# A change to a kernel

A Trainium2 kernel in raw Bass. Each change is traced through the code before it is run; then its result is given, and at the end why.

## The inputs

From the reference program:

~~~python
kernel_name = 'mk_early_fusion_d1_tok_img1024_r4_e9d396'
~~~

The reference program's inputs, by name, type and shape:

~~~text
x: float32 [4, 64, 64, 3]
txt: float32 [4, 128, 256]
L0_tok_kernel: float32 [2, 256]
L0_tok_bias: float32 [256]
L0_attn_Wqkv: float32 [256, 768]
L0_attn_bqkv: float32 [768]
L0_attn_Wout: float32 [256, 256]
L0_attn_bout: float32 [256]
L0_ffn_expert_weights: float32 [2048, 2]
L0_ffn_expert_indices: int32 [2048, 2]
L0_ffn_w1_A: float32 [512, 256]
L0_ffn_w1_B: float32 [512, 1024]
L0_ffn_w2_A: float32 [512, 1024]
L0_ffn_w2_B: float32 [512, 256]
~~~

## The kernel

This version passes the check below. Parts that the changes do not touch are left out, as marked.

~~~python
import math
from contextlib import ExitStack
import numpy as np
import concourse.bass as bass
from concourse import mybir
F32 = mybir.dt.float32
BF16 = mybir.dt.bfloat16
ALU = mybir.AluOpType
ACT = mybir.ActivationFunctionType
AX = mybir.AxisListType
ds = bass.ds
P = 128
NB = 4
NG = 4096
NX = 128
NT = NG // P
TILES = NT + 1
CH = NG // 512
D = 256
# ... lines 20 to 23 left out
STEPS = 16
# ... lines 25 to 40 left out
for _name, _n in (("ident", 128), ("trig", 32), ("mask8", 8), ("sel3", 128), ("sel1", 128), ("e3", 4),
# ... lines 42 to 45 left out
def constants():
    c = np.zeros((P, NCONST), np.float32)
# ... lines 48 to 50 left out
    part("ident")[:] = np.eye(P, dtype=np.float32)
    theta = np.linspace(0.0, 2.0 * np.pi, STEPS, dtype=np.float32).astype(np.float64)
    part("trig")[:, 0:16] = np.cos(theta)
    part("trig")[:, 16:32] = np.sin(theta)
    for ch in range(P):
        part("mask8")[ch, ch // DH] = 1.0
    for n in (1, 2, 3):
        for col in B_COLS[n]:
            part("sel3")[0, col] = 1.0
            part("sel3")[1, col + 1] = 1.0
    for col in A_COLS[1]:
        part("sel3")[2, col + 3] = 1.0
        part("sel1")[0, col + 3] = 1.0
# ... lines 64 to 81 left out
    part("iota8")[:] = np.arange(E, dtype=np.float32)
    member = np.zeros((P, TILES, LM), np.float32)
    for n in range(TILES):
        for p in range(P):
            token = NG + p if n == NT else (n // 16) * 2048 + p * 16 + n % 16
            member[p, n, token // GROUP] = 1.0 / GROUP
    return c, member.reshape(P, TILES * LM)
def build(nc, x, txt, tok_kernel, tok_bias, wqkv, bqkv, wout, bout, ew, ei, w1a_t, w1b, w2a_t, w2b,
          consts, member, out):
    ctx = ExitStack()
    with ctx:
# ... lines 93 to 99 left out
        arena = sb("arena", [P, 18432])
        taken = [0]
        def view(shape, dt=F32):
            n = int(np.prod(shape[1:]))
# ... lines 104 to 115 left out
        def con(name):
            a, b = LAYOUT[name]
            return sb_const[:, a:b]
        ident = con("ident")
# ... lines 120 to 132 left out
        bout_all = sb("bout_all", [P, D])
        kt4 = sb("kt4", [P, 2, 4])
        prod = sb("prod", [P, 2, 6])
        gram = sb("gram", [P, 6])
# ... lines 137 to 141 left out
        xb = sb("xb", [P, NT, 3])
        ang = [view([P, NT, STEPS]) for _ in range(2)]
        rnd = [view([P, NT, STEPS]) for _ in range(2)]
        sin_a = view([P, NT, STEPS])
        abs_a = view([P, NT, STEPS])
        re = view([P, NT, STEPS])
        im = view([P, NT, STEPS])
        tre = view([P, 4, NT, 8])
        st = sb("st", [P, 4, NT])
        reim = sb("reim", [P, NT, 2])
        sd = sb("sd", [P, NT])
        rstd = sb("rstd", [P, NT])
        cf = sb("cf", [P, TILES, 32])
        ce = sb("ce", [P, NT, 4])
        tc = view([P, TILES, P], BF16)
        coef_t = sb("coef_t", [P, TILES * P], BF16)
        tx = sb("tx", [P, D])
        txr = sb("txr", [P, D])
# ... lines 160 to 203 left out
        assert taken[0] == 18432
# ... lines 205 to 220 left out
        s_w = sem("s_w")
        s_zero = sem("s_zero")
        s_xin = sem("s_xin")
        s_txin = sem("s_txin")
        pool_step = sem("pool_step")
# ... lines 226 to 232 stand in the diff
            s3_pe s3_exp pv3_pe cfw_ready c3_sb o3_ps w3_ready z_ps z_ready
            s1m_pe s1m_used m1t_ps m1t_sb s1_pe p1_ready ud_pe u_ready d_ready dt_ps dt_used rd_ready rdb_ready
            rdt_ps o_ready out_ps out_ready out_stored0 out_stored1
            f_zero f_in f_x f_e f_we f_wet_ps f_wet f_var f_sd f_xn f_xnt_ps f_xnt f_l0 f_mid f_wx_ps f_wx f_l1 f_gelu
            f_l2 f_y2 f_out_ps f_out f_stored""".split()}
        C9 = CH + 1
# ... lines 239 to 243 left out
        def first(v):
            return isinstance(v, int) and v == 0
# ... lines 246 to 250 left out
        def score_units():
            return [(p, d) for p in range(PAIRS) for d in range(CH // 2)] + [(None, CH // 2)]
        def pinv_steps():
            steps = [("init", 0)] + [(s, k) for k in range(ITERS) for s in ("square", "poly", "next")]
            units = score_units()
            plan = []
            for s, k in steps:
                for half in range(2):
                    plan.append((s, k, half, units[:1]))
# ... lines 260 to 272 stand in the diff
            def load_text(b):
                if not first(b):
                    sp.wait_ge(S["tx_used"], b)
                sp.dma_start(tx[:, :], txt[ds(b, 1), :, :].rearrange("o p n -> p (o n)")).then_inc(s_txin, 16)
            load_points(0)
            sp.dma_start(wq[:, :, :], wqkv.rearrange("(k p) n -> p k n", p=P)).then_inc(s_w, 16)
            sp.dma_start(bq[:, :], bqkv).then_inc(s_w, 16)
            sp.dma_start(kb[0:2, :], tok_kernel).then_inc(s_w, 16)
            sp.dma_start(kb[2:3, :], tok_bias).then_inc(s_w, 16)
            sp.dma_start(bo[:, :], bout).then_inc(s_w, 16)
            sp.dma_start(wo[:, :, :], wout.rearrange("(k p) n -> p k n", p=P)).then_inc(s_w, 16)
            sp.dma_start(sb_member[:, :, :], member.rearrange("p (n j) -> p n j", n=TILES)).then_inc(s_w, 16)
            load_text(0)
            def store_path(b, k):
                sp.wait_ge(S["out_ready"], past(2 * (C9 * b + k) + 2))
                rows = out[ds(b, 1), 2048 * (k // 4):2048 * (k // 4) + 2048, :].rearrange(
                    "o (p n) c -> p (o n) c", n=16)
                sp.dma_start(rows[:, 4 * (k % 4):4 * (k % 4) + 4, :], out_sb[:, k % 2, :, :]).then_inc(
                    S[f"out_stored{k % 2}"], 16)
            def stores(b):
                for k in range(CH):
                    store_path(b, k)
                sp.wait_ge(S["out_ready"], past(2 * (C9 * b + CH) + 2))
                sp.dma_start(out[ds(b, 1), NG:NG + NX, :].rearrange("o p c -> p (o c)"),
                             out_sb[:, 0, 0, :]).then_inc(S["out_stored0"], 16)
            with sp.Fori(0, NB - 1) as b:
# ... lines 299 to 301 left out
            sp.wait_ge(S["z_ready"], NB)
            for half in range(2):
                w1b_v = w1b.rearrange("(e r) f -> r e f", e=E)
                sp.dma_start(w1b_z[64 * half:64 * half + 64, half:E:2, :], w1b_v[:, half:E:2, :]).then_inc(S["f_in"], 16)
            sp.dma_start(w1a_s, w1a_t.rearrange("(k p) n -> p k n", p=P)).then_inc(S["f_in"], 16)
            sp.dma_start(w2a_s, w2a_t.rearrange("(k p) n -> p k n", p=P)).then_inc(S["f_in"], 16)
            sp.dma_start(w2b_s, w2b.rearrange("(k p) n -> p k n", p=P)).then_inc(S["f_in"], 16)
            sp.dma_start(ew_s[:, :, :], ew.rearrange("p (n k) -> p n k", k=2)).then_inc(S["f_e"], 16)
            sp.dma_start(ei_s[:, :, :], ei.rearrange("p (n k) -> p n k", k=2)).then_inc(S["f_e"], 16)
            sp.wait_ge(S["out_stored0"], past(16 * 5))
            sp.wait_ge(S["out_stored1"], past(16 * 4))
            ffn_rows = out[0:1, 0:FFN_T, :].rearrange("o (p n) c -> p (o n) c", n=FT)
            sp.dma_start(x1, ffn_rows).then_inc(S["f_x"], 16)
            stores(NB - 1)
            sp.wait_ge(S["out_stored0"], past(16 * 5 * NB))
            sp.wait_ge(S["out_stored1"], past(16 * 4 * NB))
            with sp.Fori(0, FT // 4) as c:
                sp.wait_ge(S["f_out"], 2 * c + 2)
                sp.dma_start(ffn_rows[:, ds(4 * c, 4), :], out_sb[:, 0, :, :]).then_inc(S["f_stored"], 16)
# ... lines 321 to 328 stand in the diff
                pool.memset(t, 0.0).then_inc(s_zero, 1)
            pool.memset(eps_col[:, :], EPS).then_inc(s_zero, 1)
            pool.memset(halfpi[:, :], math.pi / 2).then_inc(s_zero, 1)
            pool.memset(ones_row[:, :], 1.0).then_inc(s_zero, 1)
            pool.memset(mean_w[:, :], 1.0 / D).then_inc(s_zero, 1)
# ... lines 334 to 396 stand in the diff
                pool.wait_ge(S["rd_ready"], c + 1)
                pool.wait_ge(S["rdt_ps"], past(2 * c))
                waiting()
                pool.tensor_scalar(rd_all[:, :, :, :],
                                   rd[:, :, :].rearrange("p n (h o) -> p n h o", o=1).to_broadcast([P, 4, H, DH]),
                                   1.0, 0.0, ALU.mult, ALU.add).then_inc(S["rdb_ready"], 1)
            def batch(b, last):
                if not last:
                    tokens(b + 1)
                if last:
                    pool.wait_ge(S["z_ready"], NB)
                    for half in range(2):
                        pool.memset(w1b_z[64 - 64 * half:128 - 64 * half, half:E:2, :], 0.0).then_inc(S["f_zero"], 1)
                        pool.wait_ge(S["f_zero"], half + 1)
# ... lines 411 to 424 stand in the diff
                act.activation(abs_a[:, :, :], ang[0][:, :, :], ACT.Abs, scale=0.5).then_inc(S["sin_ready"], 1)
# ... lines 426 to 432 stand in the diff
                act.activation(sd[:, :], st[:, 3, :], ACT.Sqrt, bias=eps_col[:, :]).then_inc(S["sd_ready"], 1)
                act.wait_ge(S["txvar_ready"], b + 1)
                act.activation(txsd[:, 0:1], txmv[:, 1:2], ACT.Sqrt, bias=eps_col[:, :]).then_inc(S["sd_ready"], 1)
            def setup_sequence(b):
                for i in range(5):
                    act.wait_ge(S["coef_ps"], C9 * b + 2 * i + 1)
                    w = 512 if i < 4 else P
                    act.activation(coef_t[:, 1024 * i:1024 * i + w], psb(0)[:, 0:w], ACT.Copy).then_inc(
                        S["coef_act"], 1)
                act.wait_ge(S["qkx_ps"], b + 1)
                act.activation(qkv_x[:, 0:512], ps[:, 3, :], ACT.Copy).then_inc(S["qkx_sb"], 1)
                act.activation(qkv_x[:, 512:768], ps[:, 4, 0:256], ACT.Copy).then_inc(S["qkx_sb"], 1)
                for i, (g, bank, half) in enumerate(G_ORDER):
                    act.wait_ge(S["g_ps"], 4 * b + i + 1)
                    for r in (slice(0, 32), slice(64, 128)):
                        ins = act.activation(g[r, 512 * half:512 * half + 512], ps[r, bank, :], ACT.Copy)
                    ins.then_inc(S["g_first"], 1)
                    if i == 0:
                        act.wait_ge(S["s2_sub"], b + 1)
                        act.activation(s2[:, :, :], s2[:, :, :], ACT.Exp).then_inc(S["s2_exp"], 1)
                for i in range(2):
                    act.wait_ge(S["xt_ps"], 2 * b + i + 1)
                    act.activation(xt[:, 4 * i:4 * i + 4, :], ps[:, i, :].rearrange("p (n c) -> p n c", n=4),
                                   ACT.Copy).then_inc(S["xt_sb"], 1)
            def pseudo_inverse(b):
# ... lines 458 to 479 left out
                assert done[0] == PI_ACT and pe[0] == PI_PE
# ... lines 481 to 484 left out
            def landmark_probs(b):
                if not first(b):
# ... lines 487 to 494 left out
                with act.Fori(1, CH) as k:
                    more(k)
                act.wait_ge(S["pv3_pe"], 17 * b + 15)
                exp3(b, NT, 0)
            def group(b, k, g, pp, w):
                c = C9 * b + k
                if pp == 0:
                    if first(k):
                        act.wait_ge(S["o3_ps"], b + 1)
                    elif not first(c):
# ... lines 505 to 507 left out
            def u_copy(b, k, g, par, w):
                c = C9 * b + k
                act.wait_ge(S["ud_pe"], past(2 * c + g + 1))
                act.activation(u_sb[:, par, g, 0:w], ps[:, 4, 0:w], ACT.Copy).then_inc(S["u_ready"], 1)
            def out_copy(b, kp, par):
                cp = C9 * b + kp
                act.wait_ge(S["out_ps"], past(2 * cp + 2))
                act.activation(out_sb[:, par, 2:4, :], ps[:, 6, :].rearrange("p (n c) -> p n c", n=2),
                               ACT.Copy).then_inc(S["out_ready"], 1)
            def chunk(b, k, par, w, before):
                for pp in range(4):
                    group(b, k, 0, pp, w)
                group(b, k, 1, 0, w)
                u_copy(b, k, 0, par, w)
                if before:
                    out_copy(b, k - 2, par)
                for pp in range(1, 4):
                    group(b, k, 1, pp, w)
                u_copy(b, k, 1, par, w)
            def batch(b, last):
                setup_sequence(b)
                if not last:
# ... lines 530 to 532 left out
                if not last:
                    deviations(b + 1)
                chunk(b, 0, 0, 512, False)
                chunk(b, 1, 1, 512, False)
                with act.Fori(1, CH // 2 - 1) as i:
                    chunk(b, 2 * i, 0, 512, True)
                    chunk(b, 2 * i + 1, 1, 512, True)
                chunk(b, CH - 2, 0, 512, True)
                chunk(b, CH - 1, 1, 512, True)
                chunk(b, CH, 0, P, True)
                out_copy(b, CH - 1, 1)
# ... lines 544 to 546 left out
            with act.Fori(0, NB - 1) as b:
                batch(b, False)
            batch(NB - 1, True)
# ... lines 550 to 555 left out
                        for e in range(2):
                            act.wait_ge(S["f_l1"], 2 * u + e + 1)
                            act.activation(hid[:, e, f % 2, :], ps[:, 2 * (f % 2) + e, :], ACT.Gelu).then_inc(
                                S["f_gelu"], 1)
        @block.vector
# ... lines 561 to 567 stand in the diff
            def split(dst, src, width):
                r = split_r[64:128, 0:width]
                dve.tensor_copy(dst[0:32], src[0:32])
                step(dve.tensor_copy(dst[64:128], src[64:128]))
                return lower_parts(dst, src, width)
            def lower_parts(dst, src, width):
                r = split_r[64:128, 0:width]
                step(dve.tensor_tensor(r, src[64:128], dst[64:128], ALU.subtract))
                step(dve.tensor_copy(dst[64:128], r))
                return dve.tensor_tensor(dst[96:128], split_r[96:128, 0:width], dst[96:128], ALU.subtract)
            def split_g(b, i):
                g, bank, half = G_ORDER[i]
                dve.wait_ge(S["g_first"], 4 * b + i + 1)
                if i:
                    dve.wait_ge(S["g_ready"], 4 * b + i)
                lower_parts(g[:, 512 * half:512 * half + 512], ps[:, bank, :], 512).then_inc(S["g_ready"], 1)
# ... lines 584 to 589 stand in the diff
            dve.tensor_copy(g1[32:64, :], con("negind")[32:64])
            dve.tensor_scalar(id7[:, :], ident, 7.0, None, ALU.mult)
            dve.tensor_scalar(id13[:, :], ident, 13.0, None, ALU.mult)
            dve.tensor_scalar(wq[:, :, 0:D], wq[:, :, 0:D], DH ** -0.5, None, ALU.mult)
            dve.tensor_scalar(bq[:, 0:D], bq[:, 0:D], DH ** -0.5, None, ALU.mult)
            step(dve.tensor_reduce(ksum[:, 0:1], kb[:, :], AX.X, ALU.add))
            step(dve.tensor_scalar(ksum[:, 1:2], ksum[:, 0:1], 1.0 / D, None, ALU.mult))
            dve.tensor_scalar(kbc[:, :], kb[:, :], ksum[:, 1:2], None, ALU.subtract).then_inc(S["kbc_ready"], 1)
            dve.wait_ge(S["kt_ps"], 1)
            step(dve.tensor_copy(kt4[:, :, 0:3], ps[:, 0, 0:8].rearrange("p (k c) -> p k c", k=2)[:, :, 0:3]))
            dve.tensor_tensor(prod[:, :, 0:3], kt4[:, :, 0:3], kt4[:, :, 0:3], ALU.mult)
            dve.tensor_tensor(prod[:, :, 3:5], kt4[:, :, 0:2], kt4[:, :, 1:3], ALU.mult)
            dve.tensor_tensor(prod[:, :, 5:6], kt4[:, :, 0:1], kt4[:, :, 2:3], ALU.mult).then_inc(S["kt4_ready"], 1)
            dve.wait_ge(S["gram_ps"], 1)
            dve.tensor_copy(gram[:, 0:3], ps[:, 1, 0:3])
            dve.tensor_scalar(gram[:, 3:6], ps[:, 1, 3:6], 2.0, None, ALU.mult).then_inc(S["gram_sb"], 1)
# ... lines 606 to 609 left out
            for n in (1, 2, 3):
                for col in A_COLS[n]:
                    dve.tensor_copy(mt[:, :, col:col + 4], ps[:, 4, 0:16].rearrange("p (n c) -> p n c", n=4))
            dve.wait_ge(S["v4_ps"], 1)
            for half in range(2):
                dve.tensor_copy(v4x[:, 4 * half:4 * half + 4, 0:32],
                                ps[:, 5, 128 * half:128 * half + 128].rearrange("p (n c) -> p n c", n=4))
                dve.tensor_copy(v4x[:, 4 * half:4 * half + 4, 32:33],
                                con("col32")[:, half:half + 1].rearrange("p (a b) -> p a b", a=1).to_broadcast([P, 4, 1]))
            dve.wait_ge(S["bout_ps"], 1)
# ... lines 620 to 657 stand in the diff
                    S["txnt_sb"], 1)
                for i in range(4):
                    dve.wait_ge(S["coef_ps"], C9 * b + 2 * i + 2)
                    dve.tensor_copy(coef_t[:, 1024 * i + 512:1024 * i + 1024], psb(1)[:, 0:512]).then_inc(
                        S["coef_dve"], 1)
                dve.wait_ge(S["lm_ps"], b + 1)
                dve.tensor_copy(lm_c[:, :], ps[0:4, 6, 0:LM]).then_inc(S["lm_sb"], 1)
                dve.wait_ge(S["qkxt_ps"], b + 1)
                dve.tensor_copy(qk_xt[:, :, :], ps[:, 5, :].rearrange("p (n c) -> p n c", n=4)).then_inc(
# ... lines 667 to 669 left out
                mask = con("mask8").rearrange("p (h o) -> p h o", o=1).to_broadcast([P, 8, LM])
                for t, part in ((kl_bd, 2), (ql_bd, 0)):
                    for half in range(2):
                        ins = dve.tensor_tensor(t[:, half, :, :], qkl[:, part + half, :, :].to_broadcast([P, 8, LM]),
                                                mask, ALU.mult)
# ... lines 675 to 681 left out
                dve.tensor_tensor(s2[:, :, :], s2_ps,
                                  s2m[:, 0, :].rearrange("p (n o) -> p n o", o=1).to_broadcast([P, PAIRS, LM]),
                                  ALU.subtract).then_inc(S["s2_sub"], 1)
                split_g(b, 0)
                dve.wait_ge(S["s2_exp"], b + 1)
                step(dve.tensor_reduce(s2m[:, 0, :], s2[:, :, :], AX.X, ALU.add))
                step(dve.reciprocal(s2m[:, 1, :], s2m[:, 0, :]))
                for i in range(2):
                    r = slice(64 * i, 64 * i + 64)
                    ins = dve.tensor_tensor(
                        xbd[r, :, 64 * i:64 * i + 64], s2[r, :, :],
                        s2m[r, 1, :].rearrange("p (n o) -> p n o", o=1).to_broadcast([64, PAIRS, LM]), ALU.mult)
# ... lines 694 to 696 left out
            def pseudo_inverse(b):
                pe, act_n, units = [0, 0], [0, 0], [0]
                for s, k, half, fill in pinv_steps():
# ... lines 700 to 702 left out
                    def eye(t):
                        return t[:, :].rearrange("p (o c) -> p o c", o=1).to_broadcast([P, 4, P])
                    pe[half] += 1
                    if s == "init" or (s == "next" and k < ITERS - 1):
                        dve.wait_ge(S[f"pi_act{half}"], past(PI_ACT * b + act_n[half] + 1))
                        act_n[half] += 2 if s == "init" else 3
                        dve.scalar_tensor_tensor(out=y7[:, rows, :], in0=ym[:, rows, :], scalar=-1.0, in1=eye(id7),
                                                 op0=ALU.mult, op1=ALU.add)
                        dve.scalar_tensor_tensor(out=ylin[:, rows, :], in0=ym[:, rows, :], scalar=-15.0,
                                                 in1=eye(id13), op0=ALU.mult, op1=ALU.add).then_inc(
# ... lines 713 to 715 left out
                    elif s == "poly":
                        dve.wait_ge(S[f"pi_pe{half}"], PI_PE * b + pe[half])
                        dve.wait_ge(S[f"pi_dve{half}"], past(PI_DVE * b + 2 * k + 1))
                        dve.tensor_tensor(qm[:, rows, :], bank(1), ylin[:, rows, :], ALU.add).then_inc(
# ... lines 720 to 732 left out
                dve.tensor_scalar(g3[32:64, :], ps[32:64, 6:8, :].rearrange("p a c -> p (a c)"), -1.0, None,
                                  ALU.mult).then_inc(S["g3_shift"], 1)
# ... lines 735 to 738 left out
            def landmark_values(b):
                for k in range(2):
                    weights(b, k, k)
                with dve.Fori(1, CH // 2) as i:
# ... lines 743 to 749 left out
                for i in range(2):
                    r = slice(64 * i, 64 * i + 64)
                    ins = dve.tensor_tensor(
                        w3[r, :, :], o3[r, :, 16 * i:16 * i + 16],
                        w3r[r, :].rearrange("p (n o) -> p n o", o=1).to_broadcast([64, PAIRS, DH]), ALU.mult)
# ... lines 755 to 770 left out
            def denominators(b, kp, w):
# ... lines 772 to 774 left out
                dve.tensor_reduce(d_t[:, 0:n, :], ps[:, 7, 0:w].rearrange("p (n q h) -> p n h q", n=n, q=4)[:, :, 0:H, :],
                                  AX.X, ALU.add).then_inc(S["dt_used"], 1)
                dve.wait_ge(S["dt_used"], cp + 1)
                if not first(cp):
                    dve.wait_ge(S["rdb_ready"], past(cp))
                dve.reciprocal(rd[:, 0:n, :], d_t[:, 0:n, :]).then_inc(S["rd_ready"], 1)
            def normalise(b, kp, g, par, w):
# ... lines 782 to 786 left out
                dve.tensor_tensor(o_sb[:, g, 0:w], ps[:, 7, 0:w], u_sb[:, par, g, 0:w], ALU.mult).then_inc(
# ... lines 788 to 792 left out
            def out_copy(b, kp, par, i):
                dve.wait_ge(S["out_ps"], past(2 * (C9 * b + kp) + 1))
                dve.wait_ge(S[f"out_stored{par}"], past(16 * ((5 - par) * b + i)))
                dve.tensor_copy(out_sb[:, par, 0:2, :], ps[:, 6, :].rearrange("p (n c) -> p n c", n=2)).then_inc(
                    S["out_ready"], 1)
            def text_out(b):
                cp = C9 * b + CH
# ... lines 800 to 806 stand in the diff
                    denominators(b, k - 1, 512)
                if nxt:
                    row_max(b, k + 1, 0, text_next)
                if prev:
                    normalise(b, k - 1, 0, 1 - par, 512)
                if rows:
                    row_max(b, k + 1, 1, False)
                if prev:
                    normalise(b, k - 1, 1, 1 - par, 512)
                if rows:
                    row_max(b, k + 1, 2, False)
                    row_max(b, k + 1, 3, False)
# ... lines 819 to 861 stand in the diff
            for k in range(2):
                iota = con("iota8").rearrange("p (o e) -> p o e", o=1).to_broadcast([P, FT, E])
                step(dve.tensor_tensor(eq[:, k, :, :], ei_f[:, :, k:k + 1].to_broadcast([P, FT, E]), iota, ALU.is_equal))
                step(dve.tensor_tensor(eq[:, k, :, :], eq[:, k, :, :], ew_s[:, :, k:k + 1].to_broadcast([P, FT, E]),
                                       ALU.mult))
            dve.tensor_tensor(eq[:, 0, :, :], eq[:, 0, :, :], eq[:, 1, :, :], ALU.add).then_inc(S["f_we"], 1)
# ... lines 868 to 876 left out
            def normalise_rows(c):
                if not first(c):
                    dve.wait_ge(S["f_xnt_ps"], 2 * c)
                for j in range(4):
                    ins = dve.tensor_scalar(xn[:, j, :], x1[:, ds(4 * c + j, 1), :].rearrange("p o c -> p (o c)"),
                                            fmv[:, ds(4 * c + j, 1), 0:1].rearrange("p a b -> p (a b)"),
                                            fsd[:, 1, ds(4 * c + j, 1)], ALU.subtract, ALU.mult)
# ... lines 884 to 889 left out
            def out_rows(c):
                for i in range(2):
# ... lines 892 to 894 left out
                    dve.tensor_tensor(out_sb[:, 0, 2 * i:2 * i + 2, :], ps[:, 6 + i, :].rearrange("p (n c) -> p n c", n=2),
                                      x1[:, ds(4 * c + 2 * i, 2), :], ALU.add).then_inc(S["f_out"], 1)
            def experts(c, last):
# ... lines 898 to 900 left out
                if not first(c):
                    out_rows(c - 1)
                for p in range(E // 2):
                    if p == 1 and not last:
                        normalise_rows(c + 1)
                    dve.wait_ge(S["f_wx_ps"], 4 * c + p + 1)
                    if not (first(c) and p == 0):
                        dve.wait_ge(S["f_y2"], 4 * c + p)
                    dve.tensor_copy(wx[:, :], ps[:, 6, :]).then_inc(S["f_wx"], 1)
                    if p == 2 and not last:
# ... lines 911 to 913 left out
                    dve.tensor_tensor(y2[:, p, :], ps[:, 4 + p % 2, :], wx[:, :], ALU.mult).then_inc(S["f_y2"], 1)
            normalise_rows(0)
            dve.wait_ge(S["out_stored0"], past(16 * 5 * NB))
# ... lines 917 to 927 left out
        def _(pe):
# ... lines 929 to 936 left out
            e3 = con("e3")[0:1, :]
            for i, (a, n) in enumerate(((0, 512), (512, 256))):
# ... lines 939 to 949 left out
            for half in range(2):
                ins = pe.matmul(ps[:, 5, 128 * half:128 * half + 128],
                                con("selV")[0:4, 128 * half:128 * half + 128],
                                m4[:, 512 + 128 * half:640 + 128 * half], start=True, stop=True)
            ins.then_inc(S["v4_ps"], 1)
            pe.matmul(ps[:, 6, 0:256], con("sel3")[0:3, :], kb[:, :], start=True, stop=False)
            pe.matmul(ps[:, 6, 0:256], con("sel1")[0:1, :], bo[:, :], start=False, stop=True)
            pe.matmul(ps[:, 7, 0:256], ones_row[:, :], bo[:, :], start=True, stop=True).then_inc(S["bout_ps"], 1)
            pe.wait_ge(S["setup_sb"], 1)
            def setup_sequence(b):
# ... lines 960 to 963 left out
                pe.wait_ge(S["tc_ready"], b + 1)
                def text_qkv():
                    pe.wait_ge(S["txnt_sb"], b + 1)
                    for i, (a, n) in enumerate(((0, 512), (512, 256))):
# ... lines 968 to 973 left out
                for i in range(C9):
# ... lines 975 to 978 left out
                    for j in range(4 if i < CH else 1):
                        ins = pe.transpose(psb(i % 2)[:, 128 * j:128 * j + 128], tc[:, 4 * i + j, :], identb[:, :])
                    ins.then_inc(S["coef_ps"], 1)
                for n in range(NT):
                    ins = pe.matmul(ps[0:32, 6, 0:LM], cf[:, n, :], sb_member[:, n, :], start=n == 0, stop=n == NT - 1)
# ... lines 984 to 989 left out
                for n in range(4):
                    o = ps[:, 7, LM * n:LM * n + LM]
                    pe.matmul(o, m4[:, 128 * n:128 * n + 128], lm_c[:, :], start=True, stop=False)
                    ins = pe.matmul(o, qkv_x[:, 128 * n:128 * n + 128], sb_member[:, NT, :], start=False, stop=True)
# ... lines 994 to 1012 left out
            def pseudo_inverse(b):
                act_n, dve_n, units = [0, 0], [0, 0], [0]
                pe.wait_ge(S["xt_sb"], 2 * b + 2)
                for s, k, half, fill in pinv_steps():
# ... lines 1017 to 1047 left out
                    for p, d in fill:
                        if units[0] == 0:
                            pe.wait_ge(S["g_ready"], 4 * b + 2)
                        if units[0] or not first(b):
# ... lines 1052 to 1072 left out
            def landmark_values(b):
# ... lines 1074 to 1088 left out
                def two(b, k, half, start, pair):
                    pe.wait_ge(S["cfw_ready"], CH * b + k + 1)
                    pe.wait_ge(S["s3_exp"], TILES * b + 4 * k + 2 * pair + 2)
                    stop = isinstance(k, int) and k == CH - 1 and pair == 1
                    gather(2 * pair, 4 * half + 2 * pair, start, False)
                    gather(2 * pair + 1, 4 * half + 2 * pair + 1, start, stop).then_inc(S["pv3_pe"], 1)
                def chunk(k, half):
                    for j in range(4):
                        n = 4 * k + j
                        if not (isinstance(k, int) and k == 0 and j < 2):
                            pe.wait_ge(S["s3_exp"], TILES * b + n - 1)
                        score(n, j)
                        if j == 1 and not first(k):
                            two(b, k - 1, 1 - half, False, 1)
                        if j == 3:
                            two(b, k, half, first(k), 0)
                chunk(0, 0)
                chunk(1, 1)
                with pe.Fori(1, CH // 2) as i:
                    k = 2 * i
                    chunk(k, 0)
                    chunk(k + 1, 1)
                pe.wait_ge(S["s3_exp"], TILES * b + NT - 1)
                score(NT, 0, True)
                two(b, CH - 1, 1, False, 1)
                pe.wait_ge(S["s3_exp"], TILES * (b + 1))
                for i in range(2):
                    ins = pe.matmul(ps[32 * i:32 * i + 32, 4, :], cf[:, NT, :], p3[:, 0, 512 * i:512 * i + 512],
# ... lines 1117 to 1130 left out
            def row_scores(b, k, j):
                t = 4 * (C9 * b + k) + j
                if not first(t):
# ... lines 1134 to 1138 left out
            def text_row_scores(b):
                pe.wait_ge(S["s1m_used"], past(4 * (C9 * b + CH)))
# ... lines 1141 to 1206 left out
            def chunk(b, k, w, prev, before, nxt):
                text = isinstance(k, int) and k == CH
                text_next = nxt and isinstance(k, int) and k == CH - 1
                rows = nxt and not text_next
                if prev:
                    turn_denominators(b, k - 1, 4)
                pe.wait_ge(S["m1t_sb"], C9 * b + k + 1)
                scores(b, k, 0, (0, 1), w, text)
                if text_next:
                    text_row_scores(b)
                elif rows:
                    row_scores(b, k + 1, 0)
                if before:
                    project(b, k - 2, 1, (0, 1))
                scores(b, k, 0, (2, 3), w, text)
                if prev:
                    turn_reciprocals(b, k - 1, 0, 4)
                scores(b, k, 1, (0,), w, text)
                if rows:
                    row_scores(b, k + 1, 1)
                values(b, k, 0, w)
                scores(b, k, 1, (1,), w, text)
                if prev:
                    turn_reciprocals(b, k - 1, 1, 4)
                scores(b, k, 1, (2,), w, text)
                if rows:
                    row_scores(b, k + 1, 2)
                scores(b, k, 1, (3,), w, text)
                if prev:
                    project(b, k - 1, 0, (0,))
                if rows:
                    row_scores(b, k + 1, 3)
                values(b, k, 1, w)
                if nxt:
                    max_rows(b, k + 1, 1 if text_next else 4)
                if prev:
                    project(b, k - 1, 0, (1,))
            def batch(b):
                pe.wait_ge(S["out_ready"], past(2 * C9 * b))
                setup_sequence(b)
# ... lines 1247 to 1251 left out
                chunk(b, 0, 512, False, False, True)
                chunk(b, 1, 512, True, False, True)
                with pe.Fori(1, CH // 2 - 1) as i:
                    chunk(b, 2 * i, 512, True, True, True)
                    chunk(b, 2 * i + 1, 512, True, True, True)
                chunk(b, CH - 2, 512, True, True, True)
                chunk(b, CH - 1, 512, True, True, True)
                chunk(b, CH, P, True, True, False)
                project(b, CH - 1, 1, (0, 1))
                turn_denominators(b, CH, 1)
                turn_reciprocals(b, CH, 0, 1)
                turn_reciprocals(b, CH, 1, 1)
                project(b, CH, 0, (0,), True)
            with pe.Fori(0, NB) as b:
                batch(b)
            pe.wait_ge(S["out_ready"], past(2 * C9 * NB))
# ... lines 1268 to 1289 left out
            def experts(c, last):
                pe.wait_ge(S["f_xnt"], 2 * c + 2)
                for p in range(E // 2):
                    if p >= 2:
                        pe.wait_ge(S["f_mid"], 4 * c + p - 1)
                    elif not first(c):
# ... lines 1296 to 1300 left out
                if not first(c):
                    out_rows(c - 1)
                for p in range(E // 2):
                    if not (first(c) and p == 0):
                        pe.wait_ge(S["f_wx"], 4 * c + p)
                    if p == 0 and not first(c):
                        pe.wait_ge(S["f_out"], 2 * c)
                    if p == 3 and not last:
                        pe.wait_ge(S["f_xnt"], 2 * c + 3)
                    pe.matmul(ps[:, 6, :], con("selE")[:, 128 * p:128 * p + 128], we_t[:, ds(512 * c, 512)],
                              start=True, stop=True).then_inc(S["f_wx_ps"], 1)
                    if p == 2 and not last:
# ... lines 1313 to 1327 left out
                    for f in range(FB):
                        u = (4 * c + p) * FB + f
                        if not (first(c) and p == 0 and f < 2):
# ... lines 1331 to 1346 left out
def kernel(x, txt, L0_tok_kernel, L0_tok_bias, L0_attn_Wqkv, L0_attn_bqkv, L0_attn_Wout, L0_attn_bout,
# ... lines 1348 to 1351 left out
    arrays = {
        "x": np.asarray(x).reshape(NB, 2, P, 48), "txt": np.asarray(txt),
        "tok_kernel": np.asarray(L0_tok_kernel), "tok_bias": np.asarray(L0_tok_bias).reshape(1, D),
        "wqkv": np.asarray(L0_attn_Wqkv), "bqkv": np.asarray(L0_attn_bqkv).reshape(1, 3 * D),
        "wout": np.asarray(L0_attn_Wout), "bout": np.asarray(L0_attn_bout).reshape(1, D),
        "ew": np.asarray(L0_ffn_expert_weights).reshape(P, 2 * FT),
        "ei": np.asarray(L0_ffn_expert_indices).reshape(P, 2 * FT),
        "w1a_t": np.asarray(L0_ffn_w1_A).T, "w1b": np.asarray(L0_ffn_w1_B),
        "w2a_t": np.asarray(L0_ffn_w2_A).T, "w2b": np.asarray(L0_ffn_w2_B),
        "consts": consts, "member": member,
    }
    arrays = {k: np.ascontiguousarray(v) for k, v in arrays.items()}
    nc = bacc.Bacc("TRN2", target_bir_lowering=False, num_devices=1)
    args = [nc.dram_tensor(k, v.shape, mybir.dt.from_np(v.dtype), kind="ExternalInput").ap() for k, v in arrays.items()]
    out = nc.dram_tensor("out", (NB, NG + NX, D), F32, kind="ExternalOutput").ap()
# ... lines 1367 to 1369 left out
~~~

## The check

Each version is built for the chip and then run in the instruction-level simulator with its race detector on. The run must end, and the outputs must be finite and agree with the reference within bounds. A version can fail by a data race, a semaphore race, a deadlock, NaN or inf, wrong values, a read of memory that it has not written, or a refusal by the build. The simulator fills memory that was never written with NaN and refuses most reads of bytes that still belong to an earlier tile.

## Change 1, to the kernel above

~~~diff
--- before.py
+++ after.py
@@ -226,7 +226,7 @@
         dve_step = sem("dve_step")
         S = {n: sem(n) for n in """
             kbc_ready kt_ps kt4_ready gram_ps m4_ps m4_sb mt_ps v4_ps resw_ps bout_ps setup_sb gram_sb
-            ang_ready sin_ready var_ready sd_ready txvar_ready tc_ready tx_used
+            ang0_ready ang1_ready sin_ready var_ready sd_ready txvar_ready tc_ready tx_used
             txn_ready txnt_ps txnt_sb coef_ps coef_act coef_dve qkx_ps qkx_sb lm_ps lm_sb qkxt_ps qkxt_sb
             qkl_ps klbd_ready qlbd_ready g_ps g_first g_ready s2_ps s2_sub s2_exp xbd_ready xt_ps xt_sb
             pi_pe0 pi_pe1 pi_act0 pi_act1 pi_dve0 pi_dve1 s3m_pe s3m_used m3_ready m3_ps g3_shift
@@ -260,13 +260,61 @@
                     units = units[1:]
             assert len(units) == 0
             return plan
+        def angles(engine, step, i, scratch):
+            trig = con("trig")[:, 16 * i:16 * i + 16].rearrange("p (o k) -> p o k", o=1).to_broadcast([P, NT, STEPS])
+            period = (4 * math.pi, math.pi)[i]
+            magic = 1.5 * 2.0 ** 23
+            a, turns, multiple = ang[i][:, :, :], scratch[0][:, :, :], scratch[1][:, :, :]
+            c1 = math.floor(period * 32) / 32
+            def col(j):
+                return xb[:, :, j:j + 1].to_broadcast([P, NT, STEPS])
+            step(engine.tensor_tensor(a, col(2), trig, ALU.mult))
+            step(engine.tensor_tensor(a, a, col(i), ALU.add), True)
+            step(engine.tensor_scalar(turns, a, 1.0 / period, magic, ALU.mult, ALU.add), True)
+            step(engine.tensor_scalar(multiple, turns, -magic, -c1, ALU.add, ALU.mult))
+            step(engine.tensor_tensor(a, a, multiple, ALU.add), True)
+            step(engine.tensor_scalar(multiple, turns, -magic, c1 - period, ALU.add, ALU.mult))
+            step(engine.tensor_tensor(a, a, multiple, ALU.add), True)
+            lim = float(np.nextafter(np.float32(period / 2), np.float32(0)))
+            engine.tensor_scalar(a, a, lim, -lim, ALU.min, ALU.max).then_inc(S[f"ang{i}_ready"], 1)
+        def products(engine, step, b, waiting):
+            engine.wait_ge(S["sin_ready"], 4 * b + 4)
+            step(engine.tensor_tensor(im[:, :, :], sin_a[:, :, :], im[:, :, :], ALU.mult))
+            w = STEPS // 2
+            while w:
+                last = w == 1
+                r0, r1, i0, i1 = re[:, :, 0:w], re[:, :, w:2 * w], im[:, :, 0:w], im[:, :, w:2 * w]
+                t = [tre[:, j, :, 0:w] for j in range(4)]
+                for o, (p_, q_) in zip(t, ((r0, r1), (i0, i1), (r0, i1), (i0, r1))):
+                    step(engine.tensor_tensor(o, p_, q_, ALU.mult))
+                if last:
+                    if not first(b):
+                        engine.wait_ge(S["tc_ready"], b)
+                    r0, i0 = reim[:, :, 0:1], reim[:, :, 1:2]
+                step(engine.tensor_tensor(r0, t[0], t[1], ALU.subtract))
+                step(engine.tensor_tensor(i0, t[2], t[3], ALU.add), last)
+                w //= 2
+            r, i = reim[:, :, 0], reim[:, :, 1]
+            u, v, w_, x_ = (st[:, j, :] for j in range(4))
+            step(engine.tensor_scalar(u, r, gram[:, 0:1], gram[:, 5:6], ALU.mult, ALU.add), True)
+            step(engine.tensor_scalar(w_, i, gram[:, 3:4], 0.0, ALU.mult, ALU.add))
+            step(engine.tensor_tensor(u, u, w_, ALU.add))
+            step(engine.tensor_tensor(u, u, r, ALU.mult), True)
+            step(engine.tensor_scalar(v, i, gram[:, 1:2], gram[:, 4:5], ALU.mult, ALU.add))
+            step(engine.tensor_tensor(v, v, i, ALU.mult))
+            step(engine.tensor_tensor(u, u, v, ALU.add))
+            if not first(b):
+                engine.wait_ge(S["sd_ready"], 2 * b)
+            waiting()
+            engine.tensor_scalar(x_, u, gram[:, 2:3], 0.0, ALU.add, ALU.max).then_inc(S["var_ready"], 1)
         block = ctx.enter_context(nc.Block())
         @block.sync
         def _(sp):
             sp.dma_start(sb_const[:, :], consts).then_inc(s_const, 16)
             def load_points(b):
                 if not first(b):
-                    sp.wait_ge(S["ang_ready"], 2 * b)
+                    for i in range(2):
+                        sp.wait_ge(S[f"ang{i}_ready"], b)
                 for half in range(2):
                     sp.dma_start(xb[:, 16 * half:16 * half + 16, :],
                                  x[ds(b, 1), half, :, :].rearrange("o p (n c) -> p (o n) c", c=3)).then_inc(s_xin, 16)
@@ -321,8 +369,9 @@
             sp.wait_ge(S["f_stored"], past(16 * (FT // 4)))
         @block.gpsimd
         def _(pool):
-            POOL_STEPS = 14 + 1 + 24 + 7
-            count = [0]
+            ANGLE_STEPS = 7
+            POOL_STEPS = 2 * ANGLE_STEPS + 1 + 24 + 7
+            count, base = [0], [0]
             def waiting():
                 pool.tensor_tensor(waiter[:, :], eps_col[:, :], eps_col[:, :], ALU.mult)
             for t in (cf[:, :, :], tc, mt[:, :, :], xbd, m3z[:, :, :], z_bd[:, :, :], kt4[:, :, :], v4x[:, :, :]):
@@ -334,63 +383,18 @@
             pool.wait_ge(s_zero, 12)
             pool.memset(cf[:, :, 3:4], 1.0).then_inc(s_zero, 1)
             pool.memset(tc[:, :, ONEROW:ONEROW + 1], 1.0).then_inc(s_zero, 1)
-            cosb, sinb = (con("trig")[:, 16 * i:16 * i + 16].rearrange("p (o k) -> p o k", o=1).to_broadcast(
-                [P, NT, STEPS]) for i in range(2))
+            def step(ins, scalar=False):
+                count[0] += 1
+                ins.then_inc(pool_step, 1)
+                pool.wait_ge(pool_step, base[0] + count[0])
+                if scalar:
+                    waiting()
             def tokens(b):
-                count[0] = 0
-                def step(ins, scalar=False):
-                    count[0] += 1
-                    ins.then_inc(pool_step, 1)
-                    pool.wait_ge(pool_step, POOL_STEPS * b + count[0])
-                    if scalar:
-                        waiting()
-                def col(i):
-                    return xb[:, :, i:i + 1].to_broadcast([P, NT, STEPS])
+                base[0], count[0] = ANGLE_STEPS + POOL_STEPS * (b - 1), 0
                 pool.wait_ge(s_xin, 32 * b + 32)
-                magic = 1.5 * 2.0 ** 23
-                for i, (trig, period) in enumerate(((cosb, 4 * math.pi), (sinb, math.pi))):
-                    a = ang[i][:, :, :]
-                    c1 = math.floor(period * 32) / 32
-                    step(pool.tensor_tensor(a, col(2), trig, ALU.mult))
-                    step(pool.tensor_tensor(a, a, col(i), ALU.add), True)
-                    step(pool.tensor_scalar(rnd[0][:, :, :], a, 1.0 / period, magic, ALU.mult, ALU.add), True)
-                    step(pool.tensor_scalar(rnd[1][:, :, :], rnd[0][:, :, :], -magic, -c1, ALU.add, ALU.mult))
-                    step(pool.tensor_tensor(a, a, rnd[1][:, :, :], ALU.add), True)
-                    step(pool.tensor_scalar(rnd[1][:, :, :], rnd[0][:, :, :], -magic, c1 - period, ALU.add, ALU.mult))
-                    step(pool.tensor_tensor(a, a, rnd[1][:, :, :], ALU.add), True)
-                    lim = float(np.nextafter(np.float32(period / 2), np.float32(0)))
-                    pool.tensor_scalar(a, a, lim, -lim, ALU.min, ALU.max).then_inc(S["ang_ready"], 1)
-                pool.wait_ge(S["sin_ready"], 4 * b + 4)
-                step(pool.tensor_tensor(im[:, :, :], sin_a[:, :, :], im[:, :, :], ALU.mult))
-                w = STEPS // 2
-                while w:
-                    last = w == 1
-                    r0, r1, i0, i1 = re[:, :, 0:w], re[:, :, w:2 * w], im[:, :, 0:w], im[:, :, w:2 * w]
-                    t = [tre[:, j, :, 0:w] for j in range(4)]
-                    for o, (p_, q_) in zip(t, ((r0, r1), (i0, i1), (r0, i1), (i0, r1))):
-                        step(pool.tensor_tensor(o, p_, q_, ALU.mult))
-                    if last:
-                        if not first(b):
-                            pool.wait_ge(S["tc_ready"], b)
-                        r0, i0 = reim[:, :, 0:1], reim[:, :, 1:2]
-                    step(pool.tensor_tensor(r0, t[0], t[1], ALU.subtract))
-                    step(pool.tensor_tensor(i0, t[2], t[3], ALU.add), last)
-                    w //= 2
-                r, i = reim[:, :, 0], reim[:, :, 1]
-                u, v, w_, x_ = (st[:, j, :] for j in range(4))
-                if first(b):
-                    pool.wait_ge(S["gram_sb"], 1)
-                step(pool.tensor_scalar(u, r, gram[:, 0:1], gram[:, 5:6], ALU.mult, ALU.add), True)
-                step(pool.tensor_scalar(w_, i, gram[:, 3:4], 0.0, ALU.mult, ALU.add))
-                step(pool.tensor_tensor(u, u, w_, ALU.add))
-                step(pool.tensor_tensor(u, u, r, ALU.mult), True)
-                step(pool.tensor_scalar(v, i, gram[:, 1:2], gram[:, 4:5], ALU.mult, ALU.add))
-                step(pool.tensor_tensor(v, v, i, ALU.mult))
-                step(pool.tensor_tensor(u, u, v, ALU.add))
-                if not first(b):
-                    pool.wait_ge(S["sd_ready"], 2 * b)
-                waiting()
-                pool.tensor_scalar(x_, u, gram[:, 2:3], 0.0, ALU.add, ALU.max).then_inc(S["var_ready"], 1)
+                for i in range(2):
+                    angles(pool, step, i, rnd)
+                products(pool, step, b, waiting)
                 assert count[0] == POOL_STEPS, count[0]
             def spread(b, k):
                 c = C9 * b + k
@@ -411,14 +415,15 @@
                 with pool.Fori(0, C9) as k:
                     spread(b, k)
             pool.wait_ge(s_const, 16)
-            tokens(0)
+            pool.wait_ge(s_xin, 32)
+            angles(pool, step, 1, rnd)
             with pool.Fori(0, NB - 1) as b:
                 batch(b, False)
             batch(NB - 1, True)
         @block.scalar
         def _(act):
             def sines(b):
-                act.wait_ge(S["ang_ready"], 2 * b + 1)
+                act.wait_ge(S["ang0_ready"], b + 1)
                 if not first(b):
                     act.wait_ge(S["var_ready"], b)
                 act.activation(sin_a[:, :, :], ang[0][:, :, :], ACT.Sin, scale=0.5).then_inc(S["sin_ready"], 1)
@@ -426,7 +431,7 @@
                 act.wait_ge(S["sin_ready"], 4 * b + 2)
                 act.activation(re[:, :, :], abs_a[:, :, :], ACT.Sin, bias=halfpi[:, :], scale=-1.0).then_inc(
                     S["sin_ready"], 1)
-                act.wait_ge(S["ang_ready"], 2 * b + 2)
+                act.wait_ge(S["ang1_ready"], b + 1)
                 act.activation(im[:, :, :], ang[1][:, :, :], ACT.Sin, scale=2.0).then_inc(S["sin_ready"], 1)
             def deviations(b):
                 act.wait_ge(S["var_ready"], b + 1)
@@ -561,7 +566,7 @@
         def _(dve):
             count = [0]
             base = [0]
-            def step(ins):
+            def step(ins, scalar=False):
                 count[0] += 1
                 ins.then_inc(dve_step, 1)
                 dve.wait_ge(dve_step, base[0] + count[0])
@@ -584,6 +589,8 @@
             for i, name in enumerate(FROM_ONE):
                 dve.memset(started[:, i:i + 1], 0.0).then_inc(S[name], 1)
             dve.wait_ge(s_const, 16)
+            dve.wait_ge(s_xin, 32)
+            angles(dve, step, 0, (re, im))
             dve.wait_ge(s_w, 16 * 7)
             dve.wait_ge(s_zero, 14)
             dve.tensor_copy(identb[:, :], ident)
@@ -620,38 +627,42 @@
             dve.tensor_copy(bout_all[:, :], ps[:, 7, 0:256])
             dve.memset(res_w[32:64, :], 0.0)
             split(res_w, ps[:, 6, 0:256], D).then_inc(S["setup_sb"], 1)
-            SETUP = count[0]
             PER = 23
+            PREPARE = 10
             def text_stats(b):
                 dve.wait_ge(s_txin, 16 * b + 16)
                 step(dve.bn_stats(txstat[:, :], tx[:, :]))
             def text_variance():
                 dve.bn_aggr(txmv[:, :], txstat[:, :]).then_inc(S["txvar_ready"], 1)
-            def setup_sequence(b):
+            def text_rows(b):
                 dve.wait_ge(S["sd_ready"], 2 * b + 2)
                 step(dve.reciprocal(txsd[:, 1:2], txsd[:, 0:1]))
                 dve.tensor_scalar(txn[:, :], tx[:, :], txmv[:, 0:1], txsd[:, 1:2], ALU.subtract, ALU.mult).then_inc(
                     S["txn_ready"], 1)
-                dve.tensor_tensor(txr[:, :], tx[:, :], bout_all[:, :], ALU.add).then_inc(S["tx_used"], 1)
+            def coefficients():
                 step(dve.reciprocal(rstd[:, :], sd[:, :]))
                 rb = rstd[:, :].rearrange("p (n o) -> p n o", o=1)
                 dve.tensor_copy(cf[:, 0:NT, 2:3], rb)
                 step(dve.tensor_tensor(cf[:, 0:NT, 0:2], reim[:, :, :], rb.to_broadcast([P, NT, 2]), ALU.mult))
-                def parts(src, tmp, n, cols):
-                    t = tc[:, 0:NT, :]
-                    for c in cols[1][1:]:
-                        dve.tensor_copy(t[:, :, c:c + n], src)
-                    c = cols[1][0]
-                    step(dve.tensor_copy(t[:, :, c:c + n], src))
-                    step(dve.tensor_tensor(tmp, src, t[:, :, c:c + n], ALU.subtract))
-                    for c in cols[2][1:]:
-                        dve.tensor_copy(t[:, :, c:c + n], tmp)
-                    c = cols[2][0]
-                    step(dve.tensor_copy(t[:, :, c:c + n], tmp))
-                    c3_ = cols[3][0]
-                    return dve.tensor_tensor(t[:, :, c3_:c3_ + n], tmp, t[:, :, c:c + n], ALU.subtract)
+            def parts(src, tmp, n, cols):
+                t = tc[:, 0:NT, :]
+                for c in cols[1][1:]:
+                    dve.tensor_copy(t[:, :, c:c + n], src)
+                c = cols[1][0]
+                step(dve.tensor_copy(t[:, :, c:c + n], src))
+                step(dve.tensor_tensor(tmp, src, t[:, :, c:c + n], ALU.subtract))
+                for c in cols[2][1:]:
+                    dve.tensor_copy(t[:, :, c:c + n], tmp)
+                c = cols[2][0]
+                step(dve.tensor_copy(t[:, :, c:c + n], tmp))
+                c3_ = cols[3][0]
+                return dve.tensor_tensor(t[:, :, c3_:c3_ + n], tmp, t[:, :, c:c + n], ALU.subtract)
+            def landmark_coefficient_parts():
                 step(parts(cf[:, 0:NT, 0:4], ce[:, :, :], 4, A_COLS))
+            def residual_coefficient_parts():
                 parts(reim[:, :, :], ce[:, :, 0:2], 2, B_COLS).then_inc(S["tc_ready"], 1)
+            def setup_sequence(b):
+                dve.tensor_tensor(txr[:, :], tx[:, :], bout_all[:, :], ALU.add).then_inc(S["tx_used"], 1)
                 dve.memset(g3[32:64, :], 0.0)
                 dve.wait_ge(S["txnt_ps"], b + 1)
                 dve.tensor_copy(txn_t[:, :, :], ps[:, 2, 0:256].rearrange("p (k c) -> p k c", k=2)).then_inc(
@@ -800,7 +811,7 @@
                 dve.wait_ge(S["out_ps"], past(2 * cp + 1))
                 dve.wait_ge(S["out_stored0"], past(16 * (5 * b + 4)))
                 dve.tensor_tensor(out_sb[:, 0, 0, :], ps[:, 6, 0:256], txr[:, :], ALU.add).then_inc(S["out_ready"], 2)
-            def chunk(b, k, par, w, prev, nxt, i=0):
+            def chunk(b, k, par, w, prev, nxt, i=0, between=None):
                 text_next = nxt and isinstance(k, int) and k == CH - 1
                 rows = nxt and not text_next
                 if prev:
@@ -819,43 +830,49 @@
                 d_copy(b, k, w)
                 if nxt:
                     max_rows(b, k + 1, P if text_next else 512)
+                if between:
+                    between()
                 if prev:
                     out_copy(b, k - 1, 1 - par, i)
             def batch(b, last):
                 count[0] = 0
-                base[0] = SETUP + 1 + PER * b
+                base[0] = SETUP + PER * b
                 setup_sequence(b)
                 pseudo_inverse(b)
                 landmark_values(b)
                 if not last:
                     text_stats(b + 1)
-                else:
-                    count[0] += 1
                 row_max(b, 0, 0, False)
                 if not last:
                     text_variance()
                 for j in range(1, 4):
                     row_max(b, 0, j, False)
                 max_rows(b, 0, 512)
-                chunk(b, 0, 0, 512, False, True)
-                chunk(b, 1, 1, 512, True, True, 0)
+                chunk(b, 0, 0, 512, False, True, 0, None if last else (lambda: text_rows(b + 1)))
+                chunk(b, 1, 1, 512, True, True, 0, None if last else coefficients)
                 with dve.Fori(1, CH // 2 - 1) as i:
                     chunk(b, 2 * i, 0, 512, True, True, i - 1)
                     chunk(b, 2 * i + 1, 1, 512, True, True, i)
-                chunk(b, CH - 2, 0, 512, True, True, 2)
-                chunk(b, CH - 1, 1, 512, True, True, 3)
+                chunk(b, CH - 2, 0, 512, True, True, 2, None if last else landmark_coefficient_parts)
+                chunk(b, CH - 1, 1, 512, True, True, 3, None if last else residual_coefficient_parts)
                 chunk(b, CH, 0, P, True, False, 3)
                 denominators(b, CH, P)
                 normalise(b, CH, 0, 0, P)
                 normalise(b, CH, 1, 0, P)
                 text_out(b)
-                assert count[0] == PER, count[0]
+                assert count[0] == (PER - 1 - PREPARE if last else PER), count[0]
+            products(dve, step, 0, lambda: None)
             text_stats(0)
             text_variance()
+            text_rows(0)
+            coefficients()
+            landmark_coefficient_parts()
+            residual_coefficient_parts()
+            SETUP = count[0]
             with dve.Fori(0, NB - 1) as b:
                 batch(b, False)
             batch(NB - 1, True)
-            base[0] = SETUP + PER * NB
+            base[0] = SETUP + PER * NB - 1 - PREPARE
             count[0] = 0
             dve.wait_ge(S["f_e"], 32)
             step(dve.tensor_copy(ei_f[:, :, :], ei_s[:, :, :]))
~~~

### Trace

1. The hunks, in order.
 - Semaphores: `ang_ready` becomes `ang0_ready` and `ang1_ready`.
 - `angles` and `products` become shared helpers over `ang`, `re`, `im`, `tre`, `reim`, `st`. `load_points(b)` waits for both angle semaphores at `b`.
 - Pool: the step base moves; `tokens` calls the helpers. `tokens(0)` becomes `angles(pool, step, 1, rnd)` alone.
 - ACT: `sines` waits on the split semaphores.
 - DVE: `step` accepts a flag; `angles(dve, step, 0, (re, im))` joins the prologue.
 - DVE: text rows, coefficients and `tc` parts become functions, called for batch 0 in the prologue and for `b + 1` through `between` inside `chunk`. `SETUP`, `PER`, `PREPARE` and the bases change.

2. Pool step counts. The prologue `angles` makes 7 steps, with base 0, waiting for 1 to 7. `tokens(1)` sets base 7 + 46·0 = 7. Its count is 14 + 1 + 24 + 7 = 46: four levels w = 8, 4, 2, 1 of six steps give the 24. `tokens(2)` starts at 53 and `tokens(3)` at 99. The `assert` holds.

3. DVE step counts. `text_rows` has 1, `coefficients` 2, the landmark parts 3 + 1, the residual parts 3: 10, which is `PREPARE`. With `text_stats` that is 11, so the last batch makes 23 − 11 = 12, as the assert says. `SETUP = count[0]` is taken after the prologue, before any `batch` uses it. The final base subtracts 1 + 10. These agree.

4. DVE scratch for batch 0. Does ACT overwrite `re` or `im` while DVE uses them? DVE's last read of both has completed under `step` before the clamp's `then_inc(S[f"ang{i}_ready"], 1)`. ACT starts at `act.wait_ge(S["ang0_ready"], b + 1)`, and writes `re` and `im` later. The constants and points are covered by `s_const` 16 and `s_xin` 32. Closed.

5. Two engines increment `ang0_ready`: DVE for batch 0, Pool for 1 to 3. Can Pool's increment meet ACT's wait for 1 first? Pool's comes after `pool.wait_ge(s_xin, 64)`; those loads follow SP's wait for `ang0_ready >= 1`, met only by DVE. The increments are ordered. The overwrite of `xb` is likewise ordered after both readers.

6. The removed prologue block took waits with it. Formerly Pool ran `products` of batch 0, with `wait_ge(S["sin_ready"], 4 * b + 4)`, before `tokens(1)` wrote the angles again. Now DVE has that wait, in `products(dve, step, 0, lambda: None)`. What does Pool wait for between its prologue and its next writes to `ang`?
 - The prologue writes `ang[1]` and raises `ang1_ready` to 1.
 - `batch(0)` opens with `tokens(1)`: `pool.wait_ge(s_xin, 32 * b + 32)`, that is 64.
 - `angles(pool, step, 0, rnd)` at once writes `ang[0]` through `step(engine.tensor_tensor(a, col(2), trig, ALU.mult))`; then `angles(…, 1, …)` writes `ang[1]`.
 No wait on `sin_ready` precedes these writes; the first is in `products` of batch 1, after all of them.

7. Who reads those bytes? ACT in `sines(0)`: Sin and Abs read `ang[0]`, raising `sin_ready`; the fourth activation reads `ang[1]` and raises `sin_ready` to 4. Does `s_xin` 64 imply that these reads are over? `load_points(1)` waits `ang0_ready >= 1` and `ang1_ready >= 1`. Both are raised when the angles are written, before ACT must have read anything. Through this chain SP learns nothing of ACT.

8. Could another wait on SP close it? `load_text(1)` waits for `tx_used` 1, raised by DVE in `setup_sequence(0)`, after `products` waited for `sin_ready` 4. Were `load_text(1)` issued before `load_points(1)`, the points would be ordered after ACT's reads. The SP loop body, lines 299 to 301, is left out, so that order is not printed. The prologue issues `load_points(0)` right after the constants and `load_text(0)` last. On a points-first order the write-after-read on `ang` stays open. The architecture page of the Trainium skill says the engines run in parallel and synchronize only through semaphores, so lateness of the DMA is no order.

9. Later batches: `tokens(2)` follows Pool's own `products` of batch 1, which waited for `sin_ready` 8, so ACT's reads for batch 1 are over. Only the 0-to-1 handover lost its edge.

10. `products(0)` on DVE. ACT's `sines(1)` writes `sin_a`, `re` and `im` after `var_ready` 1, which DVE raises at its end: ordered. `gram` was written by DVE far earlier, with `step` waits of `split` in between. Pool first reads `gram` after `sin_ready` 8, which follows `var_ready` 1. The removed `gram_sb` wait is replaced by that chain.

11. Coefficients moved ahead. `text_rows(b + 1)` waits `sd_ready >= 2b + 4`, which ACT gives in `deviations(b + 1)` before its chunks. That needs `var_ready` b + 2 from Pool's `products(b + 1)`, whose `tc_ready >= b + 1` was raised earlier (1 in the prologue), and `txvar_ready` b + 2, raised after `row_max(b, 0, 0, False)`. Pool does this before its `spread` loop. No cycle shows.

12. Is `cf` or `tc` still read when rewritten? PE's transposes of `tc` and the matmul over `cf` belong to setup and landmark work, whose results DVE awaited. The write of `tc` in `chunk(b, CH - 2)` is later still. `txr` is written in the next `setup_sequence`, after `text_out(b)`. `reim` is rewritten only after `tc_ready`. These close as far as printed.

13. Weighing. Counts, bases and the moved preparation are sound. The first fault is Pool's rewrite of `ang[0]` and `ang[1]` for batch 1, which no printed wait orders after ACT's reads for batch 0. ACT would often finish first in time, so wrong values are less likely than a report from the race detector. The doubt is the unprinted order of the SP loop. The forecast is a data race.

Verdict before the run: it fails with a data race (chance of passing: 27 in 100).

### Result

The version failed with a data race.

~~~text
RaceCondition: Single-core race (core 0)
WRITE(arena) without proper synchronization with prior op READ(arena) which is Activation instruction #2, but this WRITE is only synchronized with Activation instructions through #0.
Prior Instruction I-561 : ACT Activation out=[dt.float32@arena_set+2560:[[18432, 128], [1, 512]]] in=[dt.float32@arena_set:[[18432, 128], [1, 512]], 0, 0.5, 0] func=ActivationFunctionType.Abs  update:S[sin_ready]++1
Current Instruction I-299 :  PL TensorTensor wait:S[s_xin]>=R[Pool_tmp_296] out=[dt.float32@arena_set:[[18432, 128], [1, 512]]] in=[dt.float32@xb_set+2:[[96, 128], [3, 32], [0, 16]], dt.float32@sb_const_set+128:[[2486, 128], [0, 32], [1, 16]]] op=AluOpType.mult  update:S[pool_step]++1
~~~

## Trying a fix

Steps 6 and 7 found this. I-299 is Pool's first multiply of `tokens(1)`, writing `ang[0]`; I-561 is the Abs of `sines(0)`, Activation instruction #2, while `s_xin` covers only #0. Pool needs `sin_ready` 4 for batch 1, which also protects `ang[1]`.

~~~diff
--- before.py
+++ after.py
@@ -393,4 +393,5 @@
                 base[0], count[0] = ANGLE_STEPS + POOL_STEPS * (b - 1), 0
                 pool.wait_ge(s_xin, 32 * b + 32)
+                pool.wait_ge(S["sin_ready"], 4 * b)
                 for i in range(2):
                     angles(pool, step, i, rnd)
~~~

`sin_ready` reaches 4 only after all four activations of `sines(0)`, so both angle rewrites follow their readers. The next increments, from `sines(1)`, need Pool's new angles and so come after the wait. No step count changes. A cycle is unlikely, since DVE's `products` for batch 0 needs the same count. The remaining risk is a second fault in the moved coefficient work or in the left-out lines, which this race stopped the run from reaching. Chance of passing: 79 in 100.

The patched version failed with a data race.

~~~text
RaceCondition: Single-core race (core 0)
WRITE(txr) without proper synchronization with prior op READ(txr) which is DVE instruction #347, but this WRITE is only synchronized with DVE instructions through #346.
Prior Instruction I-3157 : DVE TensorTensor out=[dt.float32@out_sb_set:[[2048, 128], [1, 256]]] in=[dt.float32@ps_set+3072:[[4096, 128], [1, 256]], dt.float32@txr_set:[[256, 128], [1, 256]]] op=AluOpType.add  update:S[out_ready]+=2
Current Instruction I-2250 : DVE TensorTensor out=[dt.float32@txr_set:[[256, 128], [1, 256]]] in=[dt.float32@tx_set:[[256, 128], [1, 256]], dt.float32@bout_all_set:[[256, 128], [1, 256]]] op=AluOpType.add  update:S[tx_used]++1
~~~

### A second try, on top of the first

The race on `ang` is gone; another fault that it hid now shows. I-3157 is the add of `text_out(b)`, DVE instruction #347, reading `txr`. I-2250 is the first add of the next `setup_sequence`, writing `txr`, while DVE is known finished only through #346. Change 1 moved the `sd_ready` wait and the stepped reciprocal of the text rows out of the space between these two adds. Step 12 took program order on DVE as enough for `txr`; the detector asks for a completion wait. The repair has to wait for the `out_ready` increment of `text_out`. Each batch raises it 2 for each of its C9 paths, so `past(2 * C9 * b)`, which PE already awaits, includes that final 2. Waiting on it directly keeps the coefficients early and rests on no left-out transpose line.

~~~diff
--- before.py
+++ after.py
@@ -664,4 +664,5 @@
                 parts(reim[:, :, :], ce[:, :, 0:2], 2, B_COLS).then_inc(S["tc_ready"], 1)
             def setup_sequence(b):
+                dve.wait_ge(S["out_ready"], past(2 * C9 * b))
                 dve.tensor_tensor(txr[:, :], tx[:, :], bout_all[:, :], ALU.add).then_inc(S["tx_used"], 1)
                 dve.memset(g3[32:64, :], 0.0)
~~~

The count is complete only when `text_out(b - 1)` and ACT's copies of that batch have finished, so the old read of `txr` precedes the write. PE uses the same threshold, batch 0 included. ACT's copies need nothing from DVE's next batch, so no cycle arises, and the next increments come after this wait through PE's work. No step count changes. A further hidden race in the moved tail remains possible. Chance of passing: 82 in 100.

The patched version passed the check.

The passing run confirms both waits together on these inputs; it was not run on a chip. The patch cures both faults and keeps the split angles and the early coefficients. The `out_ready` total also holds `txr` and the next `g3` memset back for ACT's copies, which `txr` does not need; PE already awaits that total. Likewise the `sin_ready` wait holds `ang[0]` until all four activations, though its own readers are the first two. The second try says that the repair has to wait for the `out_ready` increment of `text_out`; that is too strict, since a wait that covers a later DVE instruction would order the same pair. Its threshold also rests on `past`, whose definition is among the left-out lines.

## Why change 1 failed

Two rules decide the case. The first is in the architecture page of the Trainium skill: engines run in parallel, synchronize only through semaphores, and unsynchronized access is a real hazard. A semaphore raised when the angles are written orders nothing behind their readers. Before the change Pool itself ran the products of batch 0 inside `tokens(0)`, so its own `sin_ready` wait stood before `tokens(1)`. A chip has no order for `ang` here either.

The second is the detector's: on DVE it takes an earlier compute instruction as finished only through a wait that covers its completion or an explicit drain, so program order on DVE did not free `txr`. Before the change the reciprocal in the old `setup_sequence` supplied that: it came after `text_out`, and its `step` wait on `dve_step` completed before `txr` was written. The runs show the `txr` pair only as the detector's report; that a chip would meet it is not shown.

The trace in hindsight. The forecast of a data race was right. Steps 6 and 7 decided it: no `sin_ready` wait before Pool's rewrite, and `s_xin` carries nothing of ACT's reads. Step 8 left the SP order open as unprinted; the message settles that no chain through SP covered the Abs. Step 5's `xb` overwrite and step 9's later batches hold as printed.

Step 12 was wrong about `txr`: it took "after `text_out(b)`" as closing the reuse, and the second run reported that very pair. Step 13 therefore erred in calling the moved preparation sound. For the rest, steps 11 and 12 rest partly on left-out PE and DVE lines; the patched version keeps those moves and passed.

Recounted: 7, 46, bases 7, 53, 99, and 10, 11, 12 agree. Step 1 is false in listing `PER` among the values that change: `PER = 23` is an unchanged line of the diff. `SETUP` moves, `PREPARE` is new and the bases change. The counts in step 3 use 23 and are not affected.

To carry over. When one batch's work moves to another engine or to an earlier place, list the waits that moved with it. Check what still orders each overwrite left behind after the buffer's other readers, those on the same engine included; a load gated on the producer's semaphore does not by itself order it behind them.
